# A change to a kernel

A Trainium2 kernel in raw Bass. Each change is traced through the code before it is run; then its result is given, and at the end why.

## The inputs

From the reference program:

~~~python
kernel_name = 'mk_decoder_preln_d1_seqx_r4_ae3bd0'
~~~

The reference program's inputs, by name, type and shape:

~~~text
x: float32 [8, 256, 256]
ctx_1024: float32 [8, 77, 256]
mask_BxSxS2_bk1: bool [8, 256, 77]
L0_attn_W_q: float32 [256, 256]
L0_attn_W_k: float32 [256, 256]
L0_attn_W_v: float32 [256, 256]
L0_attn_W_o: float32 [256, 256]
L0_xattn_W_Q: float32 [256, 1024]
L0_xattn_W_K: float32 [256, 1024]
L0_xattn_W_V: float32 [256, 1024]
L0_xattn_W_O: float32 [1024, 256]
L0_ffn_W_fc: float32 [1024, 256]
L0_ffn_b_fc: float32 [1024]
L0_ffn_A_fc: float32 [16, 256]
L0_ffn_B_fc: float32 [1024, 16]
L0_ffn_W_proj: float32 [256, 1024]
L0_ffn_b_proj: float32 [256]
L0_ffn_A_proj: float32 [16, 1024]
L0_ffn_B_proj: float32 [256, 16]
~~~

## The kernel

This version passes the check below. Parts that the changes do not touch are left out, as marked.

~~~python
from contextlib import ExitStack
import numpy as np
import concourse.bass as bass
from concourse import mybir
P = 128
F32 = mybir.dt.float32
F32R = mybir.dt.float32r
BF16 = mybir.dt.bfloat16
U8 = mybir.dt.uint8
ALU = mybir.AluOpType
ACT = mybir.ActivationFunctionType
AX_X = mybir.AxisListType.X
RMAX = bass.bass_isa.ReduceOp.max
# ... lines 14 to 18 left out
def decoder_layer(nc, x, ctxT, mask, wqT, wkT, wvT, woT, wQ, wK, wV, wO, wfcT, bfc, Afc, BfcT,
                  wpjT, bpj, Apj, BpjT, cos, sin, out):
    NB, T, D = x.shape
    QT = T // P
    KD = D // P
    H = 16
    DH = D // H
# ... lines 26 to 28 left out
    XD = wQ.shape[1]
    XM = XD // P
    DX = XD // H
    R = Afc.shape[0]
    F = wfcT.shape[1]
    FM = F // P
    PAIR = 2 * S2
    W = 256
    STK = 3 * DH
    SX = STK + 2
    SCALE = float(DH) ** -0.5
    XSCALE = float(DX) ** -0.5
    with ExitStack() as ctx:
        def sb(name, shape, dt=F32):
            return ctx.enter_context(nc.sbuf_tensor(name, shape, dt))
        def sem(name):
            return ctx.enter_context(nc.semaphore(name))
        bank = ctx.enter_context(nc.psum_tensor("banks", [P, 8, 512], F32))
        def halves(b, w=W):
            return bank[:, b, :].rearrange("p (a n) -> p a n", n=w)
# ... lines 49 to 55 left out
        bpj_t = sb("bpj_t", [P, D])
        def pair(name, shape):
            return sb(name + "_hi", shape, F32R), sb(name + "_lo", shape, F32R)
        wqkv = pair("wqkv", [P, KD, 3 * D])
        wo = pair("wo", [P, KD, D])
        wq2 = pair("wq2", [P, KD, XD])
        wo2 = pair("wo2", [P, XM, D])
        wfc = pair("wfc", [P, KD, F])
        wpj = pair("wpj", [P, FM, D])
        x_in = sb("x_in", [P, QT, D])
        x_res = sb("x_res", [P, QT, D])
        xn_a = sb("xn_a", [P, QT, D])
# ... lines 68 to 71 left out
        xaT = pair("xaT", [P, KD, T])
        rot = sb("rot", [P, 2, 2, T])
        rot_s = pair("rot_s", [P, 2, 2, T])
        unnorm = rot[:].rearrange("p a b t -> p (a b) t")
        attn = sb("attn", [P, QT, D])
        attn_s = [v[:] for v in pair("attn", [P, KD, T])]
# ... lines 78 to 87 left out
        x1 = sb("x1", [P, QT, D])
        x2 = sb("x2", [P, QT, D])
# ... lines 90 to 92 left out
        xbT = pair("xbT", [P, KD, T])
        q2 = pair("q2", [P, XM, T])
        hid = q2
        KW = (XM - 1) * PAIR + W
        k2 = pair("k2", [P, KW])
        v2w = sb("v2", [P, XD])
        v2 = v2w[0:S2]
# ... lines 100 to 104 left out
        c2 = pair("c2", [P, 2, T])
        LOAD = KD * XD
        work = sb("work", [P, max(2 * LOAD, 4 * T + 16 * S2 + 3 * QT * D)])
# ... lines 108 to 113 left out
        x2b, xn_b, y = (work[:, o + j * QT * D:o + (j + 1) * QT * D].rearrange("p (q d) -> p q d", q=QT)
                        for j in range(3))
        NS = NB * S2
        HS = NS // 2
        VT = -(-NS // P)
        LOAD = KD * XD
# ... lines 120 to 126 stand in the diff
        k2_dram = nc.dram_tensor("k2_dram", [2, P, XM, NS], F32, kind="Internal").ap()
        v2_dram = nc.dram_tensor("v2_dram", [NS, XD], F32, kind="Internal").ap()
        block = ctx.enter_context(nc.Block())
# ... lines 130 to 136 stand in the diff
        waited_sp, waited_dve = sem("waited_sp"), sem("waited_dve")
        x_ld, xres_ld = sem("x_ld"), sem("xres_ld")
        lna_st, lna_mv, lna_rs, xn_a_ok = sem("lna_st"), sem("lna_mv"), sem("lna_rs"), sem("xn_a_ok")
        xaT_ps, xaT_hi, xaT_lo = sem("xaT_ps"), sem("xaT_hi"), sem("xaT_lo")
        qk_ps, v_ps, v_ok = sem("qk_ps"), sem("v_ps"), sem("v_ok")
        trig, rot_ok, rot_hi, rot_lo = sem("trig"), sem("rot_ok"), sem("rot_hi"), sem("rot_lo")
        stack_ld, shift_ld = sem("stack_ld"), sem("shift_ld")
        s_ps, s_max = sem("s_ps"), sem("s_max")
        m_split, mT_ps, mT_ok = sem("m_split"), sem("mT_ps"), sem("mT_ok")
        st_ps, p_ok, pv_ps = sem("st_ps"), sem("p_ok"), sem("pv_ps")
        u_ok, ut_ps, rca_ok, att_ok = sem("u_ok"), sem("ut_ps"), sem("rca_ok"), sem("att_ok")
        atT_ps, att_hi, att_lo = sem("atT_ps"), sem("att_hi"), sem("att_lo")
        lna_ve, lnb_ve = sem("lna_ve"), sem("lnb_ve")
        o_ps, x1_ok = sem("o_ps"), sem("x1_ok")
        lnb_st, lnb_mv, lnb_rs, xn_b_ok = sem("lnb_st"), sem("lnb_mv"), sem("lnb_rs"), sem("xn_b_ok")
        xbT_ps, xbT_hi, xbT_lo = sem("xbT_ps"), sem("xbT_hi"), sem("xbT_lo")
        mask_ld, mask_ok, k2_ld, v2_ld = sem("mask_ld"), sem("mask_ok"), sem("k2_ld"), sem("v2_ld")
        q2_ps, q2_hi, q2_lo = sem("q2_ps"), sem("q2_hi"), sem("q2_lo")
        s2_ps, mx2_ok, sub_ok, e2_ok = sem("s2_ps"), sem("mx2_ok"), sem("sub_ok"), sem("e2_ok")
        sm2_ok, rc2_ok, nrm_ok = sem("sm2_ok"), sem("rc2_ok"), sem("nrm_ok")
        t2_ps, p2T_ok, c2_ps, c2_hi, c2_lo = (sem(n) for n in ("t2_ps", "p2T_ok", "c2_ps", "c2_hi", "c2_lo"))
        o2_ps, x2_ok, x2b_ok = sem("o2_ps"), sem("x2_ok"), sem("x2b_ok")
        fc_ps, gl_ok, hid_hi, hid_lo = sem("fc_ps"), sem("gl_ok"), sem("hid_hi"), sem("hid_lo")
        y_ps, y_ok, y_st = sem("y_ps"), sem("y_ok"), sem("y_st")
        def elements(first, step):
            def run(eng):
                first()
                step(0, None, 1)
                step(1, 0, 2)
                with eng.Fori(2, NB - 1) as i:
                    step(i, i - 1, i + 1)
                step(NB - 1, NB - 2, None)
# ... lines 169 to 182 stand in the diff
        def load_raw(eng, k, *views):
            if k >= 2:
                eng.wait_ge(w_lo, k - 1)
            for dst, src in views:
                eng.dma_start(dst, src).then_inc(raw_sem[k], 16)
        def tiles(k, n):
            return raw_of[k].rearrange("p (k n) -> p k n", n=n)
        def rows(w):
            return w.rearrange("(k p) n -> p k n", p=P)
        @block.sync
        def _(sp):
# ... lines 194 to 204 stand in the diff
                sp.dma_start(x_in[:], x[n].rearrange("(q p) d -> p q d", p=P)).then_inc(x_ld, 16)
            def stacks(n):
                for w, (stack, order) in enumerate(((q_stack, (0, 0, 1)), (k_stack, (0, 1, 0)))):
                    if w == 0:
                        sp.wait_ge(st_ps, H * n)
                    for piece, done in ((0, rot_hi), (1, rot_lo)):
                        sp.wait_ge(done, 2 * n + w + 1)
                        for c in range(3):
                            if order[c] != piece:
                                continue
                            for p in range(2):
                                for j in range(2):
                                    row = 64 * p + c * DH + j * HI
                                    sp.dma_start(stack[row:row + HI, :, :].bitcast(F32),
                                                 rot_s[piece][64 * p:64 * p + 64, w, j, :].bitcast(F32)
# ... lines 220 to 227 stand in the diff
                sp.dma_start(mask_u8[:], mask[b].rearrange("(q p) s -> p q s", p=P)).then_inc(mask_ld, 16)
                sp.wait_ge(s2_ps, 4 * b)
                sp.sem_inc(waited_sp, 1)
                for piece in range(2):
                    for p in range(2):
                        dst = k2[piece][64 * p:64 * p + DX, 0:XM * PAIR].bitcast(F32)
                        sp.dma_start(
                            dst.rearrange("p (m a s) -> p m a s", a=2, s=S2)[:, :, p, :],
                            k2_dram[piece, 64 * p:64 * p + DX].rearrange("p m (b s) -> p m b s", s=S2)[:, :, b, :]
                        ).then_inc(k2_ld, 16)
# ... lines 238 to 244 stand in the diff
                sp.dma_start(v2, v2_dram.rearrange("(b s) n -> b s n", s=S2)[b]).then_inc(v2_ld, 16)
            def first():
                stacks(0)
            def step(a, b, n):
                if a is not None:
                    sp.wait_ge(x1_ok, a)
                    sp.sem_inc(waited_sp, 1)
                    sp.dma_start(x_res[:], x[a].rearrange("(q p) d -> p q d", p=P)).then_inc(xres_ld, 16)
                    if n is not None:
                        load_x(n)
                    sp.wait_ge(mT_ok, a + 1)
                    for p in range(2):
                        sp.dma_start(q_stack[64 * p + STK:64 * p + SX, :, :].bitcast(F32),
# ... lines 258 to 263 left out
            elements(first, step)(sp)
        @block.gpsimd
        def _(pool):
# ... lines 267 to 276 left out
            pool.wait_ge(const_ok, 2)
            pool.tensor_copy(ident_bf[:], ident[:]).then_inc(const_ok, 1)
            pool.memset(half_a[:], -0.5)
            pool.memset(v_aug[:], 0.0).then_inc(const_ok, 1)
            pool.wait_ge(const_ok, 6)
# ... lines 282 to 305 stand in the diff
                load_raw(pool, WO2_W, (tiles(WO2_W, D), rows(wO)))
# ... lines 307 to 324 stand in the diff
                    pool.wait_ge(ut_ps, a)
                pool.tensor_tensor(rot[:, w, 0, :], tcos[:, 0, :], tsin[:, 1, :], ALU.subtract)
                pool.tensor_tensor(rot[:, w, 1, :], tcos[:, 1, :], tsin[:, 0, :], ALU.add).then_inc(rot_ok, 1)
                pool.wait_ge(rot_hi, 2 * a + w + 1)
                pool.wait_ge(rot_ok, 2 * a + w + 1)
                pool.tensor_tensor(rot_s[1][:, w], rot[:, w], rot_s[0][:, w].bitcast(F32),
                                   ALU.subtract).then_inc(rot_lo, 1)
# ... lines 332 to 339 left out
            def residual_bias(b):
                pool.wait_ge(x2_ok, b + 1)
                pool.wait_ge(y_ok, b)
                for q in range(QT):
                    last = pool.tensor_tensor(x2b[:, q, :], x2[:, q, :], bpj_t[:], ALU.add)
# ... lines 345 to 350 stand in the diff
            def step(a, b, n):
                A, B, N = a is not None, b is not None, n is not None
                if B:
                    normalise(b, 0)
                    normalise(b, 1)
                if N:
                    inverse_deviation(rs_a, lna_ve, lna_rs, n)
                if B:
                    normalise(b, 2)
# ... lines 360 to 370 stand in the diff
                    pool.wait_ge(y_ok, b + 1)
                    pool.dma_start(out[b].rearrange("(q p) d -> p q d", p=P), y).then_inc(y_st, 16)
            elements(first, step)(pool)
            pool.wait_ge(y_st, 16 * NB)
        @block.tensor
        def _(pe):
# ... lines 377 to 380 left out
            def both(pr, *index):
                return [v[index] for v in pr]
            def keys(m):
                if m == 0:
                    pe.wait_ge(w_lo, CTX_W + 1)
                for half in range(2):
                    n = 2 * m + half
                    if n >= 4:
                        pe.wait_ge(kx_lo, n - 3)
                    for k in range(KD):
                        mm = product(bank[:, 3 + n % 4, 0:HS], both(kv_w, slice(None), k, slice(m * P, m * P + P)),
                                     both(ctx_s, slice(None), k, slice(half * HS, (half + 1) * HS)),
                                     k == 0, k == KD - 1)
                    mm.then_inc(kx_ps, 1)
            def values2(t):
                if t == 0:
                    pe.wait_ge(w_lo, WV_W + 1)
                    pe.wait_ge(kx_lo, 2 * XM)
                rows = min(P, NS - t * P)
                for half in range(2):
                    n = 2 * t + half
                    if n >= 4:
                        pe.wait_ge(vx_ok, n - 3)
                    for k in range(KD):
                        mm = product(bank[0:rows, 3 + n % 4, :], both(ctx_s, slice(None), k, slice(t * P, t * P + rows)),
                                     both(kv_w, slice(None), k, slice(half * 512, (half + 1) * 512)),
                                     k == 0, k == KD - 1)
                    mm.then_inc(vx_ps, 1)
            def lora_up():
                pe.wait_ge(vx_ok, 2 * VT)
                pe.wait_ge(lora_ld, 16 * 3)
                for k in range(KD):
                    for half in range(2):
                        mm = pe.matmul(bank[:, 3 + 2 * k + half, :], x2[0:R, 0, k * P:(k + 1) * P],
                                       v2[0:R, half * 512:(half + 1) * 512], start=True, stop=True)
                mm.then_inc(lora_ps, 1)
            def lora_down():
                pe.wait_ge(lora_ld, 16 * 4)
                pe.wait_ge(wstep, 6)
                for m in range(FM):
                    mm = pe.matmul(bank[:, 3 + m // 2, (m % 2) * D:(m % 2 + 1) * D], v2[0:R, m * P:(m + 1) * P],
                                   x2[0:R, 1, :], start=True, stop=True)
                mm.then_inc(lora_ps, 1)
            def transpose_a(a):
                pe.wait_ge(xn_a_ok, a + 1)
                for k in range(KD):
                    for q in range(QT):
                        mm = pe.transpose(bank[:, 2, k * T + q * P:k * T + (q + 1) * P],
                                          xn_a[:, q, k * P:(k + 1) * P], ident[:])
                mm.then_inc(xaT_ps, 1)
            def project(a, w):
# ... lines 432 to 437 left out
                for j in range(2):
                    for k in range(KD):
                        mm = product(halves(2 - w)[:, j, :],
                                     both(wqkv, slice(None), k, slice(w * D + j * P, w * D + (j + 1) * P)),
                                     both(xaT, slice(None), k), k == 0, k == KD - 1)
                mm.then_inc(qk_ps, 1)
            def project_v(a):
                pe.wait_ge(trig, 2 * a + 1)
                for q in range(QT):
                    for k in range(KD):
                        mm = product(halves(2)[:, q, :], both(xaT, slice(None), k, slice(q * P, (q + 1) * P)),
                                     both(wqkv, slice(None), k, slice(2 * D, 3 * D)), k == 0, k == KD - 1)
                mm.then_inc(v_ps, 1)
            def scores(a, h):
                bk = h % 3
                if h == 0:
                    pe.wait_ge(stack_ld, 16 * 24 * (a + 1))
                    if not (isinstance(a, int) and a == 0):
# ... lines 456 to 462 left out
                pe.matmul(bank[:, bk, P:3 * P], ident_bf[:], causal_qk[:].rearrange("p a n -> p (a n)"),
                          start=True, stop=False, skip_group_check=True)
                rows = slice(64 * (h % 2), 64 * (h % 2) + STK)
                for q in (1, 0):
                    mm = pe.matmul(halves(bk)[:, 1 - q, :], q_stack[rows, h // 2, q * P:(q + 1) * P],
                                   k_stack[rows, h // 2, :], start=False, stop=(q == 0), skip_group_check=True)
                mm.then_inc(s_ps, 1)
            def transpose_max(a):
                pe.wait_ge(m_split, 2 * a + 2)
                for q in range(QT):
                    mm = pe.transpose(bank[0:32, 0, q * P:(q + 1) * P],
                                      mneg_s[:, q].rearrange("p a c h -> p (a c h)").bitcast(F32), ident[:])
                mm.then_inc(mT_ps, 1)
            def shifted(a, n):
# ... lines 477 to 482 left out
                pe.matmul(bank[:, bk, P:3 * P], ident_bf[:], causal_kq[:].rearrange("p a n -> p (a n)"),
                          start=True, stop=False, skip_group_check=True)
                rows = slice(64 * p, 64 * p + SX)
                for k in (1, 0):
                    mm = pe.matmul(halves(bk)[:, 1 - k, :], k_stack[rows, g, k * P:(k + 1) * P],
                                   q_stack[rows, g, :], start=False, stop=(k == 0), skip_group_check=True)
# ... lines 489 to 503 left out
            def turn_a(a):
                pe.wait_ge(u_ok, 2 * a + 2)
                for q in range(QT):
                    for g in range(4):
                        mm = pe.transpose(bank[:, q, g * P:(g + 1) * P], unnorm[:, g, q * P:(q + 1) * P], ident[:])
                mm.then_inc(ut_ps, 1)
            def turn_back_a(a):
                pe.wait_ge(att_ok, a + 1)
                for k in range(KD):
                    for q in range(QT):
                        mm = pe.transpose(bank[:, 0, k * T + q * P:k * T + (q + 1) * P],
                                          attn[:, q, k * P:(k + 1) * P], ident[:])
                mm.then_inc(atT_ps, 1)
            def output_a(a):
                pe.wait_ge(att_hi, a + 1)
                pe.wait_ge(att_lo, a + 1)
                for q in range(QT):
                    for k in range(KD):
                        mm = product(halves(0)[:, q, :], both(attn_s, slice(None), k, slice(q * P, (q + 1) * P)),
                                     both(wo, slice(None), k), k == 0, k == KD - 1)
                mm.then_inc(o_ps, 1)
            def transpose_b(b, n):
                pe.wait_ge(xn_b_ok, 2 * b + n + 1)
                for k in range(KD):
                    for q in range(QT):
                        mm = pe.transpose(bank[:, 7 * n, k * T + q * P:k * T + (q + 1) * P],
                                          xn_b[:, q, k * P:(k + 1) * P], ident[:])
                mm.then_inc(xbT_ps, 1)
            def queries(b, g):
# ... lines 533 to 536 left out
                for c in range(2):
                    m = 2 * g + c
                    for k in range(KD):
                        mm = product(halves(3 + g)[:, c, :], both(wq2, slice(None), k, slice(m * P, (m + 1) * P)),
                                     both(xbT, slice(None), k), k == 0, k == KD - 1)
# ... lines 542 to 561 left out
            def transpose2(b, g):
# ... lines 563 to 565 left out
                for c in range(2):
                    for p in range(2):
                        for q in range(QT):
                            mm = pe.transpose(bank[0:S2, 5 + c, p * T + q * P:p * T + (q + 1) * P],
                                              sc2[g % 2][:, c * QT + q, p, :], ident[:])
                mm.then_inc(t2_ps, 1)
            def weigh2(b, g):
# ... lines 573 to 575 left out
                for c in range(2):
                    for j in range(4):
                        col = (2 * g + c) * P + 32 * j
                        mm = pe.matmul(halves(5)[32 * j:32 * j + 32, c, :], v2[:, col:col + 32],
                                       p2T[:, 2 * c + j // 2, :], start=True, stop=True, skip_group_check=True)
                mm.then_inc(c2_ps, 1)
            def output2(b, g):
# ... lines 583 to 586 left out
                for c in range(2):
                    m = 2 * g + c
                    for q in range(QT):
                        mm = product(halves(7)[:, q, :], both(c2, slice(None), c, slice(q * P, (q + 1) * P)),
                                     both(wo2, slice(None), m), m == 0 and q == 0, m == XM - 1,
                                     skip_group_check=True)
                mm.then_inc(o2_ps, 1)
            def hidden(b, g):
# ... lines 595 to 598 left out
                for c in range(2):
                    m = 2 * g + c
                    for k in range(KD):
                        mm = product(halves(3 + g)[:, c, :], both(wfc, slice(None), k, slice(m * P, (m + 1) * P)),
                                     both(xbT, slice(None), k), k == 0, k == KD - 1)
                mm.then_inc(fc_ps, 1)
            def project_down(b, g):
                pe.wait_ge(hid_lo, 4 * b + g + 1)
                for c in range(2):
                    m = 2 * g + c
                    for q in range(QT):
                        mm = product(halves(7)[:, q, :], both(hid, slice(None), m, slice(q * P, (q + 1) * P)),
                                     both(wpj, slice(None), m), m == 0 and q == 0, m == FM - 1,
# ... lines 612 to 614 left out
            def first():
                pe.wait_ge(const_ok, 8)
                transpose_a(0)
                pe.wait_ge(w_lo, QKV_W + 1)
# ... lines 619 to 621 left out
            def step(a, b, n):
                A, B, N = a is not None, b is not None, n is not None
# ... lines 624 to 628 left out
                if A and not B:
                    for m in range(XM):
# ... lines 631 to 673 left out
                    output2(b, 2)
                if A and not B:
                    for t in range(VT):
                        values2(t)
                if B:
# ... lines 679 to 684 stand in the diff
                    for h in range(6):
                        shifted(a, h)
                    if N:
                        pe.wait_ge(xaT_lo, n + 1)
                    weigh(a, 0)
# ... lines 690 to 710 left out
                if N:
                    project(n, 0)
                if A:
                    turn_back_a(a)
                if N:
                    project(n, 1)
                if B:
# ... lines 718 to 724 stand in the diff
                if N:
                    project_v(n)
                if B:
                    project_down(b, 0)
                    project_down(b, 1)
                if A:
                    if not B:
                        pe.wait_ge(w_lo, PJ_W + 1)
# ... lines 733 to 735 left out
                    project_down(b, 3)
            elements(first, step)(pe)
        @block.scalar
        def _(act):
            def split_hi(k):
# ... lines 741 to 771 stand in the diff
                act.wait_ge(xaT_ps, a + 1)
                act.wait_ge(v_ps, a)
                copy(xaT[0][:].rearrange("p k t -> p (k t)"), bank[:, 2, :], xaT_hi)
            def values(a):
                act.wait_ge(v_ps, a + 1)
                act.wait_ge(pv_ps, 4 * a)
                copy(v_aug[:, :, :, 0:DH], halves(2).rearrange("p q (h d) -> p q h d", h=H), v_ok)
            def rotated(a, w):
                act.wait_ge(rot_ok, 2 * a + w + 1)
                copy(rot_s[0][:, w], rot[:, w], rot_hi)
            def maxima(a):
                act.wait_ge(mT_ps, a + 1)
                act.wait_ge(shift_ld, 32 * a)
                copy(mnegT[:], bank[0:32, 0, 0:T], mT_ok)
            def exponentials(a, n):
# ... lines 787 to 791 left out
                else:
                    act.wait_ge(pv_ps, 4 * a + n // 4 - 1)
                act.activation(probs[:, n % 8, :], bank[:, n % 2, P:4 * P], ACT.Exp, scale=SCALE).then_inc(p_ok, 1)
            def unnormalised(a, c):
# ... lines 796 to 801 stand in the diff
                copy(attn_s[0].rearrange("p k t -> p (k t)"), bank[:, 0, :], att_hi)
            def xbT_part(b, n):
                act.wait_ge(xbT_ps, 2 * b + n + 1)
                act.wait_ge(fc_ps if n == 0 else q2_ps, 4 * b + 4 * n)
                copy(xbT[0][:].rearrange("p k t -> p (k t)"), bank[:, 7 * n, :], xbT_hi)
# ... lines 807 to 814 left out
            def probabilities2(b, g):
# ... lines 816 to 820 left out
                copy(p2T.rearrange("p (c a) t -> p c (a t)", c=2), bank[0:S2, 5:7, :], p2T_ok)
            def context_hi(b, g):
                act.wait_ge(c2_ps, 4 * b + g + 1)
                act.wait_ge(o2_ps, 4 * b + g)
                copy(c2[0][:], halves(5), c2_hi)
# ... lines 826 to 834 left out
                    last = act.activation(gl[:, g % 2, c, :], halves(3 + g)[:, c, :], ACT.Gelu,
                                          bias=bfc_t[:, m:m + 1])
                last.then_inc(gl_ok, 1)
                act.wait_ge(gl_ok, 4 * b + g + 1)
                copy(hid[0][:, 2 * g:2 * g + 2], gl[:, g % 2], hid_hi)
# ... lines 840 to 850 stand in the diff
                    for g in range(4):
                        queries(b, g)
                    exponentials2(b, 0)
                    exponentials2(b, 1)
# ... lines 855 to 858 left out
                    context_hi(b, 1)
                    exponentials2(b, 3)
                    probabilities2(b, 2)
                    context_hi(b, 2)
# ... lines 863 to 880 stand in the diff
                    for h in range(8, 12):
                        exponentials(a, h)
                    unnormalised(a, 0)
# ... lines 884 to 889 stand in the diff
                    attention_hi(a)
                if N:
                    rotated(n, 0)
                if B:
                    hidden(b, 1)
# ... lines 895 to 901 stand in the diff
                    hidden(b, 3)
                if N:
                    values(n)
                if A:
# ... lines 906 to 908 left out
        def _(dve):
            def split_lo(k):
                dve.wait_ge(w_hi, k + 1)
                dve.tensor_tensor(split_to[k][1], raw_of[k], split_to[k][0].bitcast(F32),
                                  ALU.subtract).then_inc(w_lo, 1)
            def quantise(n, k):
                w = raw_of[k]
                dve.wait_ge(raw_sem[k], raw_count[k])
                dve.tensor_reduce(wmax[:, 0:1], w, AX_X, ALU.max, apply_absolute_value=True).then_inc(wmax_ok, 1)
                dve.wait_ge(wmax_all, n + 1)
                dve.tensor_scalar(wscale[:, n:n + 1], wmax[:, 1:2], 1.0 / QMAX, None, ALU.mult).then_inc(wstep, 1)
                dve.wait_ge(wstep, 6 * n + 1)
                dve.reciprocal(winv[:, n:n + 1], wscale[:, n:n + 1]).then_inc(wstep, 1)
                dve.wait_ge(wstep, 6 * n + 2)
                dve.tensor_scalar(w, w, winv[:, n:n + 1], ROUND, ALU.mult, ALU.add).then_inc(wstep, 1)
                dve.wait_ge(wstep, 6 * n + 3)
                dve.tensor_scalar(w, w, ROUND, QMAX, ALU.subtract, ALU.min).then_inc(wstep, 1)
                dve.wait_ge(wstep, 6 * n + 4)
                dve.tensor_scalar(w, w, -QMAX - 1.0, wscale[:, n:n + 1], ALU.max, ALU.mult).then_inc(wstep, 1)
                dve.wait_ge(wstep, 6 * n + 5)
                dve.wait_ge(lora_ps, n + 1)
# ... lines 930 to 942 stand in the diff
                    last = dve.bn_stats(st[:, q, :], src[:, q, :])
                last.then_inc(st_ok, 1)
                dve.wait_ge(st_ok, n + 1)
                dve.sem_inc(waited_dve, 1)
# ... lines 947 to 951 left out
            def norm(src, xn, mv, rs, sems, n):
                st_ok, mv_ok, rs_ok, xn_ok = sems
                dve.wait_ge(rs_ok, n + 1)
                for q in range(QT):
                    last = dve.tensor_scalar(xn[:, q, :], src[:, q, :], mv[:, q, 0:1], rs[:, q, :],
                                             ALU.subtract, ALU.mult)
                last.then_inc(xn_ok, 1)
            def low(dst, src, hi, done):
                dve.tensor_tensor(dst, src, hi.bitcast(F32), ALU.subtract).then_inc(done, 1)
# ... lines 961 to 968 left out
            def xaT_part(a):
                dve.wait_ge(xaT_hi, a + 1)
                low(xaT[1][:].rearrange("p k t -> p (k t)"), bank[:, 2, :],
                    xaT[0][:].rearrange("p k t -> p (k t)"), xaT_lo)
            def rotary(a, w):
                dve.wait_ge(qk_ps, 2 * a + w + 1)
                if w == 0:
                    dve.wait_ge(pv_ps, 4 * a)
                    dve.wait_ge(const_ld, 16 * 4)
                else:
                    dve.wait_ge(rot_ok, 2 * a + w)
                for dst, table in ((tcos, cos_t), (tsin, sin_t)):
                    last = dve.tensor_tensor(dst, halves(2 - w),
                                             table[:].rearrange("p t -> p () t").broadcast_to([P, 2, T]), ALU.mult)
                last.then_inc(trig, 1)
            def maxima(a, h):
# ... lines 985 to 987 left out
                for q in range(QT):
                    off = (1 - q) * W
                    last = dve.tensor_reduce(mneg[:, q, h % 2, h // 2:h // 2 + 1], bank[:, h % 3, off:off + (q + 1) * P],
# ... lines 991 to 998 left out
            def attention(a):
                dve.wait_ge(ut_ps, a + 1)
                u = bank[:, 0:QT, :].rearrange("p q (h e) -> p q h e", h=H)
                dve.reciprocal(rc_a[:], u[:, :, :, DH]).then_inc(rca_ok, 1)
                dve.wait_ge(rca_ok, a + 1)
                for q in range(QT):
                    last = dve.tensor_tensor(attn[:, q, :].rearrange("p (h d) -> p h d", h=H), u[:, q, :, 0:DH],
                                             rc_a[:, q].rearrange("p h -> p h ()").broadcast_to([P, H, DH]), ALU.mult)
                last.then_inc(att_ok, 1)
            def attention_lo(a):
                dve.wait_ge(att_hi, a + 1)
                low(attn_s[1].rearrange("p k t -> p (k t)"), bank[:, 0, :],
                    attn_s[0].rearrange("p k t -> p (k t)"), att_lo)
# ... lines 1012 to 1029 left out
            def xbT_part(b, n):
                dve.wait_ge(xbT_hi, 2 * b + n + 1)
                low(xbT[1][:].rearrange("p k t -> p (k t)"), bank[:, 7 * n, :],
                    xbT[0][:].rearrange("p k t -> p (k t)"), xbT_lo)
# ... lines 1034 to 1036 left out
            def softmax2(b, g):
                r = g % 2
                dve.wait_ge(s2_ps, 4 * b + g + 1)
                ps = bank[:, 3:5, :].rearrange("p c (q n) -> p (c q) n", q=2)[:, :, 0:PAIR] \
# ... lines 1041 to 1047 left out
                dve.tensor_tensor(sc2[r], ps, mx2[:, r].rearrange("p g a -> p g a ()").broadcast_to([P, 4, 2, S2]),
                                  ALU.subtract).then_inc(sub_ok, 1)
# ... lines 1050 to 1055 left out
            def context_lo(b, g):
                dve.wait_ge(c2_hi, 4 * b + g + 1)
                low(c2[1][:], halves(5), c2[0][:], c2_lo)
# ... lines 1059 to 1067 left out
                dve.wait_ge(x2b_ok, b + 1)
                dve.wait_ge(y_st, 16 * b)
                dve.tensor_tensor(y, halves(7), x2b, ALU.add).then_inc(y_ok, 1)
            def first():
                statistics_a(0)
# ... lines 1073 to 1081 stand in the diff
                    mask_bias(b)
                    for g in range(3):
                        queries(b, g)
                    softmax2(b, 0)
                    queries(b, 3)
# ... lines 1087 to 1092 stand in the diff
                if B:
                    sums2(b, 0)
                    softmax2(b, 1)
                if A:
                    maxima(a, 2)
# ... lines 1098 to 1105 left out
                if N:
# ... lines 1107 to 1124 left out
                    sums2(b, 3)
                if A:
                    maxima(a, 14)
                    maxima(a, 15)
                    split_max(a)
# ... lines 1130 to 1138 stand in the diff
                    context_lo(b, 3)
                if B:
                    residual_b(b)
                    statistics_b(b, 1)
                    norm_b(b, 1)
                if N:
# ... lines 1145 to 1161 stand in the diff
                    hidden_lo(b, 0)
                    hidden_lo(b, 1)
                if A:
                    residual_a(a)
                    statistics_b(a, 0)
# ... lines 1167 to 1176 left out
IN_ORDER = ["x", "ctxT", "mask", "wqT", "wkT", "wvT", "woT", "wQ", "wK", "wV", "wO", "wfcT", "bfc", "Afc", "BfcT",
            "wpjT", "bpj", "Apj", "BpjT", "cos", "sin"]
def rotary_tables(tokens, head_width, repeat):
    half = head_width // 2
    theta = np.float32(10000.0) ** (np.float32(-2.0) * np.arange(half, dtype=np.float32) / np.float32(head_width))
    angles = np.arange(tokens, dtype=np.float32)[None, :] * theta.astype(np.float32)[:, None]
    rows = [np.tile(np.repeat(f(angles).astype(np.float32), repeat, axis=0), (2, 1)) for f in (np.cos, np.sin)]
    return rows
def kernel(x, ctx_1024, mask_BxSxS2_bk1, L0_attn_W_q, L0_attn_W_k, L0_attn_W_v, L0_attn_W_o, L0_xattn_W_Q,
# ... lines 1186 to 1197 left out
    laid = {
        "x": x, "ctxT": np.asarray(ctx_1024).transpose(2, 0, 1).reshape(d, -1),
        "mask": np.asarray(mask_BxSxS2_bk1),
        "wqT": rotary_order(L0_attn_W_q), "wkT": rotary_order(L0_attn_W_k),
        "wvT": np.asarray(L0_attn_W_v).T, "woT": np.asarray(L0_attn_W_o).T,
        "wQ": L0_xattn_W_Q, "wK": L0_xattn_W_K, "wV": L0_xattn_W_V, "wO": L0_xattn_W_O,
        "wfcT": np.asarray(L0_ffn_W_fc).T, "bfc": np.asarray(L0_ffn_b_fc).reshape(f // P, P).T,
        "Afc": L0_ffn_A_fc, "BfcT": np.asarray(L0_ffn_B_fc).T,
        "wpjT": np.asarray(L0_ffn_W_proj).T, "bpj": np.asarray(L0_ffn_b_proj).reshape(1, d),
        "Apj": L0_ffn_A_proj, "BpjT": np.asarray(L0_ffn_B_proj).T, "cos": cos, "sin": sin,
# ... lines 1208 to 1218 left out
~~~

## The check

Each version is built for the chip and then run in the instruction-level simulator with its race detector on. The run must end, and the outputs must be finite and agree with the reference within bounds. A version can fail by a data race, a semaphore race, a deadlock, NaN or inf, wrong values, a read of memory that it has not written, or a refusal by the build. The simulator fills memory that was never written with NaN and refuses most reads of bytes that still belong to an earlier tile.

## Change 1, to the kernel above

~~~diff
--- before.py
+++ after.py
@@ -120,7 +120,10 @@
         raw = [work[:, 0:LOAD], work[:, LOAD:2 * LOAD]]
         kv_w = [v[:].rearrange("p m t -> p (m t)").rearrange("p (k n) -> p k n", k=KD) for v in q2]
         ctx_s = [v[:, 0:KD * NS].rearrange("p (k n) -> p k n", k=KD) for v in k2]
-        k_out = [[v[:].rearrange("p a t -> p (a t)")[:, 0:HS] for v in pr] for pr in (c2, xbT)]
+        KG = KD * F // NS
+        k_stage = [[v[:].rearrange("p k n -> p (k n)")[:, 0:KG * NS].rearrange("p (m n) -> p m n", n=NS) for v in pr]
+                   for pr in (wfc, wpj, wo2)]
+        v_stage = [v2w[:], rot[:].rearrange("p a b t -> p (a b t)")]
         wmax = sb("wmax", [P, 2])
         wscale = sb("wscale", [P, 2])
         winv = sb("winv", [P, 2])
@@ -130,7 +133,7 @@
         const_ld, const_ok, k2_zero = sem("const_ld"), sem("const_ok"), sem("k2_zero")
         raw_ld = [sem(f"raw{r}_ld") for r in range(2)] + [sem(f"raw{r}_reld") for r in range(2)]
         w_hi, w_lo = sem("w_hi"), sem("w_lo")
-        kx_ps, kx_hi, kx_lo, kx_st = sem("kx_ps"), sem("kx_hi"), sem("kx_lo"), [sem(f"kx_st{r}") for r in range(2)]
+        kx_ps, kx_hi, kx_lo, kx_st = sem("kx_ps"), sem("kx_hi"), sem("kx_lo"), sem("kx_st")
         vx_ps, vx_ok, vx_st = sem("vx_ps"), sem("vx_ok"), [sem(f"vx_st{r}") for r in range(2)]
         lora_ld, lora_ps = sem("lora_ld"), sem("lora_ps")
         wmax_ok, wmax_all, wstep = sem("wmax_ok"), sem("wmax_all"), sem("wstep")
@@ -169,14 +172,15 @@
                 step(None, NB - 1, None)
             return run
         N_CONST = 5
-        QKV_W, WO_W, WK_W, CTX_W, WV_W, WQ_W, WO2_W, FC_W, PJ_W = range(9)
+        QKV_W, WK_W, CTX_W, WV_W, WO_W, WQ_W, WO2_W, FC_W, PJ_W = range(9)
+        K_GROUPS = [(g, min(KG, XM - g)) for g in range(0, XM, KG)]
         split_to = [[v[:].rearrange("p k n -> p (k n)") for v in wqkv],
-                    [v[:].rearrange("p k n -> p (k n)") for v in wo],
                     [v.rearrange("p k n -> p (k n)") for v in kv_w],
                     [v[:, 0:KD * NS] for v in k2],
                     [v.rearrange("p k n -> p (k n)") for v in kv_w]] + [
-                    [v[:].rearrange("p k n -> p (k n)") for v in pr] for pr in (wq2, wo2, wfc, wpj)]
+                    [v[:].rearrange("p k n -> p (k n)") for v in pr] for pr in (wo, wq2, wo2, wfc, wpj)]
         raw_of = [raw[k % 2][:, 0:split_to[k][0].shape[1]] for k in range(9)]
+        V_STORES = [16 * ((VT + 1) // 2), 16 * (VT // 2)]
         RAW_DMAS = [3, 1, 1, 1, 1, 1, 1, 1, 1]
         raw_sem = [raw_ld[k] if k < 2 else raw_ld[2 + k % 2] for k in range(9)]
         raw_count = [16 * RAW_DMAS[k] if k < 2 else 16 * (k // 2) for k in range(9)]
@@ -194,11 +198,11 @@
             sp.dma_start(x_in[:], x[0].rearrange("(q p) d -> p q d", p=P)).then_inc(x_ld, 16)
             load_raw(sp, QKV_W, *[(tiles(QKV_W, 3 * D)[:, :, j * D:(j + 1) * D], rows(w))
                               for j, w in enumerate((wqT, wkT, wvT))])
+            load_raw(sp, WK_W, (tiles(WK_W, XD), rows(wK)))
             sp.dma_start(cos_t[:], cos).then_inc(const_ld, 16)
             sp.dma_start(sin_t[:], sin).then_inc(const_ld, 16)
             sp.dma_start(bfc_t[:], bfc).then_inc(const_ld, 16)
             sp.dma_start(bpj_t[:], bpj.broadcast_to([P, D])).then_inc(const_ld, 16)
-            load_raw(sp, WO_W, (tiles(WO_W, D), rows(woT)))
             def load_x(n):
                 sp.wait_ge(xn_a_ok, n)
                 sp.sem_inc(waited_sp, 1)
@@ -220,8 +224,7 @@
                                                  ).then_inc(stack_ld, 16)
             def context(b):
                 if isinstance(b, int) and b == 0:
-                    for r in range(2):
-                        sp.wait_ge(kx_st[r], 16 * 2 * XM)
+                    sp.wait_ge(kx_st, 16 * 2 * len(K_GROUPS))
                     sp.wait_ge(k2_zero, 1)
                 sp.wait_ge(mask_ok, b)
                 sp.sem_inc(waited_sp, 1)
@@ -238,7 +241,7 @@
             def context_values(b):
                 if isinstance(b, int) and b == 0:
                     for r in range(2):
-                        sp.wait_ge(vx_st[r], 16 * VT)
+                        sp.wait_ge(vx_st[r], V_STORES[r])
                     sp.wait_ge(lora_ps, 2)
                 sp.wait_ge(c2_ps, 4 * b)
                 sp.sem_inc(waited_sp, 1)
@@ -282,24 +285,18 @@
             pool.memset(v_aug[:, :, :, DH:DH + 1], 1.0).then_inc(const_ok, 1)
             pool.memset(k_stack[:].bitcast(F32), 1.0).then_inc(const_ok, 1)
             def start_b():
-                load_raw(pool, WK_W, (tiles(WK_W, XD), rows(wK)))
-                load_raw(pool, CTX_W, (tiles(CTX_W, NS), rows(ctxT)))
                 load_raw(pool, WV_W, (tiles(WV_W, XD), rows(wV)))
-                for m in range(XM):
-                    for half in range(2):
-                        n = 2 * m + half
-                        pool.wait_ge(kx_lo, n + 1)
-                        for piece in range(2):
-                            pool.dma_start(k2_dram[piece, :, m, half * HS:(half + 1) * HS],
-                                           k_out[n % 2][piece].bitcast(F32)).then_inc(kx_st[n % 2], 16)
+                load_raw(pool, WO_W, (tiles(WO_W, D), rows(woT)))
+                for c, (m, count) in enumerate(K_GROUPS):
+                    pool.wait_ge(kx_lo, 2 * (m + count))
+                    for piece in range(2):
+                        pool.dma_start(k2_dram[piece, :, m:m + count, :],
+                                       k_stage[c][piece][:, 0:count].bitcast(F32)).then_inc(kx_st, 16)
                 load_raw(pool, WQ_W, (tiles(WQ_W, XD), rows(wQ)))
                 for t in range(VT):
                     rows_t = min(P, NS - t * P)
-                    for half in range(2):
-                        n = 2 * t + half
-                        pool.wait_ge(vx_ok, n + 1)
-                        pool.dma_start(v2_dram[t * P:t * P + rows_t, half * 512:(half + 1) * 512],
-                                       v2w[0:rows_t, half * 512:(half + 1) * 512]).then_inc(vx_st[n % 2], 16)
+                    pool.wait_ge(vx_ok, 2 * t + 2)
+                    pool.dma_start(v2_dram[t * P:t * P + rows_t, :], v_stage[t % 2][0:rows_t]).then_inc(vx_st[t % 2], 16)
                 for v in k2:
                     last = pool.memset(v[:].bitcast(F32), 0.0)
                 last.then_inc(k2_zero, 1)
@@ -307,18 +304,17 @@
                 load_raw(pool, FC_W, (tiles(FC_W, F), rows(wfcT)))
                 pool.dma_start(x2[0:R, 0, :], Afc).then_inc(lora_ld, 16)
                 pool.dma_start(x2[0:R, 1, :], BpjT).then_inc(lora_ld, 16)
-                for r in range(2):
-                    pool.wait_ge(vx_st[r], 16 * VT)
+                pool.wait_ge(vx_st[0], V_STORES[0])
                 pool.dma_start(v2[0:R, :], BfcT).then_inc(lora_ld, 16)
-                load_raw(pool, PJ_W, (tiles(PJ_W, D), rows(wpjT)))
-            def quantisers():
-                for n in range(2):
-                    if n == 1:
-                        pool.wait_ge(lora_ps, 1)
-                        pool.dma_start(v2[0:R, :], Apj).then_inc(lora_ld, 16)
-                    pool.wait_ge(wmax_ok, n + 1)
-                    pool.partition_all_reduce(wmax[:, 1:2], wmax[:, 0:1], P, RMAX).then_inc(wmax_all, 1)
-                    pool.wait_ge(wstep, 6 * n + 1)
+            def quantiser(n):
+                if n == 0:
+                    load_raw(pool, PJ_W, (tiles(PJ_W, D), rows(wpjT)))
+                else:
+                    pool.wait_ge(lora_ps, 1)
+                    pool.dma_start(v2[0:R, :], Apj).then_inc(lora_ld, 16)
+                pool.wait_ge(wmax_ok, n + 1)
+                pool.partition_all_reduce(wmax[:, 1:2], wmax[:, 0:1], P, RMAX).then_inc(wmax_all, 1)
+                pool.wait_ge(wstep, 6 * n + 1)
             def rotate(a, w):
                 pool.wait_ge(trig, 2 * a + w + 1)
                 if w == 0:
@@ -345,6 +341,7 @@
                 last.then_inc(x2b_ok, 1)
             def first():
                 inverse_deviation(rs_a, lna_ve, lna_rs, 0)
+                load_raw(pool, CTX_W, (tiles(CTX_W, NS), rows(ctxT)))
                 rotate(0, 0)
                 rotate(0, 1)
                 start_b()
@@ -360,11 +357,13 @@
                     normalise(b, 3)
                     inverse_deviation(rs_b, lnb_ve, lnb_rs, 2 * b + 1)
                     residual_bias(b)
+                if A and not B:
+                    quantiser(0)
                 if N:
                     rotate(n, 0)
                     rotate(n, 1)
                 if A and not B:
-                    quantisers()
+                    quantiser(1)
                 if A:
                     inverse_deviation(rs_b, lnb_ve, lnb_rs, 2 * a)
                 if B:
@@ -679,6 +678,8 @@
                     weigh2(b, 3)
                 if N:
                     transpose_a(n)
+                if A and not B:
+                    lora_up()
                 if B:
                     output2(b, 3)
                 if A:
@@ -718,7 +719,6 @@
                     hidden(b, 2)
                     hidden(b, 3)
                 if A and not B:
-                    lora_up()
                     lora_down()
                 if A:
                     output_a(a)
@@ -741,31 +741,30 @@
                 act.wait_ge(raw_sem[k], raw_count[k])
                 if k == WV_W:
                     act.wait_ge(kx_ps, 2 * XM)
+                if k == WO2_W:
+                    act.wait_ge(kx_st, 16 * 2 * len(K_GROUPS))
                 if k == FC_W:
                     act.wait_ge(wstep, 6)
                 if k == PJ_W:
                     act.wait_ge(wstep, 12)
                 act.activation(split_to[k][0], raw_of[k], ACT.Copy).then_inc(w_hi, 1)
             def keys(m):
-                if m == 0:
-                    split_hi(WK_W)
-                    split_hi(CTX_W)
-                for n in (2 * m, 2 * m + 1):
+                for half in range(2):
+                    n = 2 * m + half
                     act.wait_ge(kx_ps, n + 1)
-                    if n >= 2:
-                        act.wait_ge(kx_st[n % 2], 32 * (n // 2))
-                    act.activation(k_out[n % 2][0], bank[:, 3 + n % 4, 0:HS], ACT.Copy).then_inc(kx_hi, 1)
-            def values2():
-                split_hi(WV_W)
-                for n in range(2 * VT):
+                    act.activation(k_stage[m // KG][0][:, m % KG, half * HS:(half + 1) * HS], bank[:, 3 + n % 4, 0:HS],
+                                   ACT.Copy).then_inc(kx_hi, 1)
+            def values2(t):
+                rows = min(P, NS - t * P)
+                if t == 1:
+                    act.wait_ge(rot_lo, 2)
+                if t >= 2:
+                    act.wait_ge(vx_st[t % 2], 16 * (t // 2))
+                for half in range(2):
+                    n = 2 * t + half
                     act.wait_ge(vx_ps, n + 1)
-                    if n >= 2:
-                        act.wait_ge(vx_st[n % 2], 16 * (n // 2))
-                    rows = min(P, NS - n // 2 * P)
-                    act.activation(v2w[0:rows, (n % 2) * 512:(n % 2 + 1) * 512], bank[0:rows, 3 + n % 4, :],
+                    act.activation(v_stage[t % 2][0:rows, half * 512:(half + 1) * 512], bank[0:rows, 3 + n % 4, :],
                                    ACT.Copy).then_inc(vx_ok, 1)
-                split_hi(WQ_W)
-                split_hi(WO2_W)
             def copy(dst, src, done):
                 act.activation(dst, src, ACT.Copy).then_inc(done, 1)
             def xaT_part(a):
@@ -796,6 +795,8 @@
                 act.wait_ge(pv_ps, 4 * a + 2 * c + 2)
                 if c == 0:
                     act.wait_ge(rot_lo, 2 * a + 2)
+                    if isinstance(a, int) and a == 0:
+                        act.wait_ge(vx_st[1], V_STORES[1])
                 copy(unnorm[:, 2 * c:2 * c + 2], halves(2), u_ok)
             def attention_hi(a):
                 act.wait_ge(atT_ps, a + 1)
@@ -840,11 +841,12 @@
             def first():
                 xaT_part(0)
                 split_hi(QKV_W)
+                split_hi(WK_W)
+                split_hi(CTX_W)
                 rotated(0, 0)
                 rotated(0, 1)
                 values(0)
                 act.wait_ge(const_ld, 16 * 4)
-                split_hi(WO_W)
             def step(a, b, n):
                 A, B, N = a is not None, b is not None, n is not None
                 if B:
@@ -863,18 +865,24 @@
                 if A and not B:
                     for m in range(XM):
                         keys(m)
+                    split_hi(WV_W)
                 if A:
                     maxima(a)
                 if B:
                     probabilities2(b, 3)
                     context_hi(b, 3)
                 if A and not B:
-                    values2()
+                    for t in range(VT):
+                        values2(t)
+                    split_hi(WO_W)
+                    split_hi(WQ_W)
                 if N:
                     xaT_part(n)
                 if A:
                     for h in range(8):
                         exponentials(a, h)
+                if A and not B:
+                    split_hi(WO2_W)
                 if B:
                     xbT_part(b, 1)
                 if A:
@@ -884,6 +892,8 @@
                     for h in range(12, 16):
                         exponentials(a, h)
                     unnormalised(a, 1)
+                if A and not B:
+                    split_hi(FC_W)
                 if B:
                     hidden(b, 0)
                 if A:
@@ -895,7 +905,6 @@
                 if N:
                     rotated(n, 1)
                 if A and not B:
-                    split_hi(FC_W)
                     split_hi(PJ_W)
                 if B:
                     hidden(b, 2)
@@ -930,13 +939,11 @@
                 dve.scalar_tensor_tensor(out=w, in0=bank[:, 3:7, :].rearrange("p b n -> p (b n)"), scalar=LORA_SCALE,
                                          in1=w, op0=ALU.mult, op1=ALU.add).then_inc(wstep, 1)
             def keys(m):
-                if m == 0:
-                    split_lo(WK_W)
-                    split_lo(CTX_W)
-                for n in (2 * m, 2 * m + 1):
+                for half in range(2):
+                    n = 2 * m + half
+                    hi, lo = (v[:, m % KG, half * HS:(half + 1) * HS] for v in k_stage[m // KG])
                     dve.wait_ge(kx_hi, n + 1)
-                    dve.tensor_tensor(k_out[n % 2][1], bank[:, 3 + n % 4, 0:HS], k_out[n % 2][0].bitcast(F32),
-                                      ALU.subtract).then_inc(kx_lo, 1)
+                    dve.tensor_tensor(lo, bank[:, 3 + n % 4, 0:HS], hi.bitcast(F32), ALU.subtract).then_inc(kx_lo, 1)
             def statistics(src, st, mv, rs, sems, ve_ok, n):
                 st_ok, mv_ok, rs_ok, xn_ok = sems
                 for q in range(QT):
@@ -1073,9 +1080,10 @@
                 norm_a(0)
                 xaT_part(0)
                 split_lo(QKV_W)
+                split_lo(WK_W)
                 rotary(0, 0)
                 rotary(0, 1)
-                split_lo(WO_W)
+                split_lo(CTX_W)
             def step(a, b, n):
                 A, B, N = a is not None, b is not None, n is not None
                 if B:
@@ -1087,6 +1095,7 @@
                 if A and not B:
                     for m in range(XM):
                         keys(m)
+                    split_lo(WV_W)
                 if A:
                     maxima(a, 0)
                     maxima(a, 1)
@@ -1130,9 +1139,8 @@
                 if B:
                     context_lo(b, 2)
                 if A and not B:
-                    split_lo(WV_W)
+                    split_lo(WO_W)
                     split_lo(WQ_W)
-                    split_lo(WO2_W)
                 if N:
                     norm_a(n)
                 if B:
@@ -1145,17 +1153,19 @@
                     xaT_part(n)
                 if B:
                     xbT_part(b, 1)
-                if A:
-                    attention(a)
-                if N:
-                    rotary(n, 0)
-                if A:
-                    attention_lo(a)
-                if N:
-                    rotary(n, 1)
-                if A and not B:
+                if A and not B:
+                    split_lo(WO2_W)
                     quantise(0, FC_W)
                     split_lo(FC_W)
+                if A:
+                    attention(a)
+                if N:
+                    rotary(n, 0)
+                if A:
+                    attention_lo(a)
+                if N:
+                    rotary(n, 1)
+                if A and not B:
                     quantise(1, PJ_W)
                     split_lo(PJ_W)
                 if B:
~~~

### Trace

1. The hunks in order.
- Setup: `k_out` (c2, xbT) becomes `k_stage` over wfc, wpj, wo2; `v_stage` is v2w and rot. `KG = KD * F // NS`.
- `kx_st` becomes one semaphore.
- Weight order becomes QKV 0, WK 1, CTX 2, WV 3, WO 4, WQ 5, WO2 6, FC 7, PJ 8; `K_GROUPS`, `V_STORES` are added.
- SP: WK is loaded early, WO moves to Pool; the waits in `context` and `context_values` change.
- Pool: grouped K stores, whole-row V stores, CTX load in `first`, `quantiser(n)` split, PJ load moved into `quantiser(0)`.
- PE: `lora_up` moves before the shifted scores.
- ACT: a `kx_st` wait at WO2, new `keys` and `values2`, a `vx_st[1]` wait in `unnormalised`, moved splits.
- DVE: `keys` rewritten, splits moved, `quantise(0)` before `attention`.

2. Shapes. `v2w` has 2*512 columns, so XD=1024 and XM=8. The LoRA result fills four banks of 512, so F=1024, D=256, KD=2. rot holds 2*2*256=1024 fp32, exactly one V row. Each of wfc, wpj, wo2 holds 2048 elements per partition and `KG*NS <= 2048`. Is `k_stage` long enough? It has three entries; KG must be at least 3, so NS at most 682. The definition of S2 is left out. With KG=3 the groups are (0,3),(3,3),(6,2), and m=7 uses entry 2, slot 1. The printed lines do not show NS, so this stays a residual risk.

3. Raw slots. Load k waits `w_lo >= k-1`. CTX needs 1 (QKV consumed), WV 2, WO 3, WQ 4, WO2 5, FC 6, PJ 7. Counts: raw_ld[2] gets CTX 16, WO 32, WO2 48, PJ 64; raw_ld[3] gets WV 16, WQ 32, FC 48. `16 * (k // 2)` gives the same. Each load on a semaphore is issued only after the previous one in that slot was consumed, so no partial counts mix. ACT and DVE both split in the order 0 to 8.

4. Does `first` hang? DVE: QKV, WK, rotary(0,0), rotary(0,1), CTX. The second rotary waits `rot_ok >= 1`, incremented by Pool before its `rot_hi` wait. Pool issued CTX before `rotate(0,0)`, needing only w_lo 1. ACT splits CTX before `rotated(0,0)`; its split needs only that DMA. DVE's CTX split then needs w_hi 3. No cycle.

5. K staging. PE's `keys(0)` waits w_lo 3. ACT writes hi into stage m//3, DVE subtracts into lo after `kx_hi n+1`, and PE reuses a bank after `kx_lo n-3`. For n=0, n=7 and n=15 the bank is 3, 6 and 6. Pool stores at kx_lo 6, 12, 16. Six DMAs make 96 on `kx_st`; both consumers wait 16*2*3=96, never a partial value. Can a weight overwrite a stage early? WO2's hi split waits 96; its lo split waits w_hi 7 behind it; FC and PJ follow on ACT and through w_hi on DVE. Those buffers have no earlier user in view.

6. WV overwrites kv_w: ACT waits `kx_ps >= 16`, so the key matmuls have finished reading; DVE follows through w_hi 4. Its DMA needs only w_lo 2, and Pool reaches it after the rotations that ACT serves in `first`.

7. V staging. t=0 writes v2w. t=1 writes rot after `rot_lo >= 2`; the subtract behind rot_lo waited on rot_hi 2, so both readers are done. t=2 waits vx_st[0] 16, t=3 waits vx_st[1] 16, t=4 waits vx_st[0] 32. Pool stores at vx_ok 2t+2, one DMA per t. Totals: for VT=5, 48 and 32, matching `V_STORES`. The last odd store still reads rot when `unnormalised(0,0)` wants to write it: the added `act.wait_ge(vx_st[1], V_STORES[1])` holds it. The c=1 copy comes later on ACT. Pool's next rotation of rot waits ut_ps, which comes after those copies.
BfcT overwrites v2 only; even stores alone matter and are waited. SP waits both parities before reading v2_dram.

8. The k2 memset follows the last `vx_ok` wait, so every matmul reading ctx_s is complete.

9. Moved `lora_up`: PE waits `lora_ld >= 48` after `transpose_a(1)`. That transpose needs `norm_a(1)`, which needs Pool's `inverse_deviation`, which stands after all of `start_b`. What can block `start_b`? Its highest load wait is FC, w_lo 6. DVE does WO and WQ before `norm_a(n)`, and ACT does both before `xaT_part(n)`. A PJ load there would want 7, with WO2 split only after xaT_part; it has moved to `quantiser(0)`. The order closes without a cycle.

10. Next, ACT: exponentials 0..7, WO2, 8..11, unnormalised, 12..15, unnormalised, FC. PE's `xaT_lo` wait is served by DVE before WO2. DVE's WO2 split needs w_hi 7, which needs PE's shifted scores, all after lora_up and reachable. `quantise(0)` needs wmax_all 1; Pool first loads PJ on w_lo 7, already done by DVE. It also needs lora_ps 1, already issued. ACT's FC split gets wstep 6, then DVE runs `attention`; `attention_hi` follows FC on ACT. Consistent.

11. Pool then rotates element 1: trig 3 from rotary(1,0), rot_hi 3 from ACT after attention_hi, trig 4 after attention_lo. Only then does `quantiser(1)` load Apj. PE has already passed `project(n,1)` and waits in `lora_down` for 64. ACT's PJ split waits wstep 12 after `rotated(n,1)`. No engine owes an earlier item.

12. PSUM: lora_up fills banks 3 to 6 after vx_ok 2VT. Until quantise(0) reads them, printed PE work in step 0 uses banks 0 to 2; lora_down waits wstep 6. Some of the bank choices in `weigh` are left out, but `unnormalised` reads its result from bank 2.

13. Is wo ready at `output_a`? PE no longer gets it from the keys wait, since CTX+1 is 3 while WO needs 5. A chain exists: split_lo(WO) gives w_lo 5, Pool waits w_lo 6 before FC and the LoRA DMAs, and PE waits lora_ld 48. DVE increments w_lo in order, so 6 implies both. The hi half precedes through w_hi. Closed.

14. New operands: ACT and DVE read PSUM and write SBUF; Pool touches only SBUF and DRAM by DMA. The fp32 bitcasts keep 4-byte elements.

15. Weighing: no unordered access and no wait cycle was found. The riskiest new access is V rows in rot, closed by `act.wait_ge(vx_st[1], V_STORES[1])`; next comes wo, closed by the lora_ld chain. The unseen NS is the main doubt. The forecast is a pass.

Verdict before the run: it passes the check (chance of passing: 86 in 100).

### Result

The version passed the check.

## Why change 1 passed

A near version deadlocked:

~~~text
DeadlockException: Deadlock detected!
simulate(): machine quiescent with 23 timeline(s) still parked — deadlock:
  core 0 I-111: parked on SemWait { wait: SyncWait { sync_type: semaphore, id: 147, ant_name: Some("st_ps"), wait_mode: sem_ge_imm, wait_value: Some(16), wait_reg: None }, receive_overhead_ns: 0 }
  core 0 I-3372: parked on SemWait { wait: SyncWait { sync_type: semaphore, id: 130, ant_name: Some("xaT_ps"), wait_mode: sem_ge_imm, wait_value: Some(2), wait_reg: None }, receive_overhead_ns: 4 }
[cut]
~~~

From that version to this one:

~~~diff
--- before.py
+++ after.py
@@ -307,7 +307,8 @@
                 pool.wait_ge(vx_st[0], V_STORES[0])
                 pool.dma_start(v2[0:R, :], BfcT).then_inc(lora_ld, 16)
-                load_raw(pool, PJ_W, (tiles(PJ_W, D), rows(wpjT)))
             def quantiser(n):
-                if n == 1:
+                if n == 0:
+                    load_raw(pool, PJ_W, (tiles(PJ_W, D), rows(wpjT)))
+                else:
                     pool.wait_ge(lora_ps, 1)
                     pool.dma_start(v2[0:R, :], Apj).then_inc(lora_ld, 16)
~~~

The case rests on where the PJ load stands. `load_raw` makes the issuing queue wait for `w_lo` to reach `k - 1`, which is 7 for PJ_W = 8, and the seventh increment is `split_lo(WO2_W)`. DVE reaches that only after `norm_a(n)` and `xaT_part(n)`. `norm_a(1)` needs Pool's `inverse_deviation(rs_a, lna_ve, lna_rs, n)`, which stands after `start_b` in Pool's order.

The near version kept the PJ load at the end of `start_b`. Pool would wait there for 7 while DVE waited for Pool. No `norm_a(1)` means no `transpose_a(1)`. The message fits: the wait on `xaT_ps` for 2 is likely ACT's `xaT_part(1)`, and the wait on `st_ps` for 16 is likely SP's `stacks(1)`, `sp.wait_ge(st_ps, H * n)`. The Pool wait itself is not among the printed lines, so that link comes from the code.

Here `if n == 0: load_raw(pool, PJ_W, ...)` comes after `inverse_deviation`. The highest `w_lo` wait left in `start_b` is FC's 6, met by WO and WQ, which DVE splits before `norm_a(n)`. DVE then splits WO2 before `quantise(0, FC_W)`, so Pool gets 7 before DVE needs `wmax_all`. The rule, that a queue must not wait on work needing its own later instruction, follows from the code.

On a chip. No chip run of this version is shown, and a pass in the simulator leaves that open.

The trace in hindsight. The forecast was right. Step 9 decided it: "A PJ load there would want 7, with WO2 split only after xaT_part" is exactly the near version's fault, and step 10 closes the new place. Step 2 left NS open, and the count of six K stores and 96 in step 5 takes KG = 3 as given; VT = 5 in step 7 is likewise an assumed example. Step 12 rests partly on left-out bank choices. The pass settles for these inputs in the simulator that `k_stage` has entries enough and that no bank conflict was reported; it does not confirm KG = 3.

To carry over. When weight loads are reordered behind a counting semaphore, work out for each `load_raw` which split supplies its `k - 1`, and check that this split does not depend on an instruction the loading queue issues later.
